# Layer norm, decay-scan projection and top-6 routed mixture of experts

A Trainium2 kernel in Tile, and a series of changes to it. Each change is traced through the code, then its result is given.

The kernel normalises 2048 tokens, transposes them through PSUM, computes router logits, and builds per-expert token tables with one-hot matmuls. A scan path projects the tokens, runs a decayed recurrence along each sequence, and writes `base_d`; float32 operands are split into high and low parts, and `mm3` sums three products. The 32 routed experts follow in order of load, with gathers and weight loads issued two experts ahead, and a shared expert then adds its output to the weighted gathers from `y_d`. A guarded block handles tokens beyond each expert's fast-path size. Tile orders all of this through data dependencies and slot reuse: each tag in pools `ep` and `psum` owns a fixed number of slots, and a slot is reused only when every access to its earlier tile is done.

## The inputs

The reference program's inputs, by name, type and shape:

~~~text
L0_attn_x: float32 [4, 512, 512]
L0_attn_W_in: float32 [512, 512]
L0_attn_W_out: float32 [512, 512]
L0_attn_decay: float32 [512]
L0_attn_bias: float32 [512]
L0_ffn_wg_router: float32 [32, 512]
L0_ffn_w_gate: float32 [32, 512, 352]
L0_ffn_w_up: float32 [32, 512, 352]
L0_ffn_w_down: float32 [32, 352, 512]
L0_ffn_ws_gate: float32 [512, 704]
L0_ffn_ws_up: float32 [512, 704]
L0_ffn_ws_down: float32 [704, 512]
~~~

## The kernel

This version passes the check below.

~~~python
from contextlib import ExitStack
import concourse.bass as bass
import concourse.tile as tile
from concourse import mybir
from concourse._compat import with_exitstack
from concourse.bass import ds
from concourse.masks import make_identity
F32 = mybir.dt.float32
F32R = mybir.dt.float32r
F16 = mybir.dt.float16
I32 = mybir.dt.int32
U32 = mybir.dt.uint32
AF = mybir.ActivationFunctionType
ALU = mybir.AluOpType
AX = mybir.AxisListType
PSUM = bass.MemoryType.PSUM
DRAM = bass.MemoryType.DRAM
P = 128
T = 2048
D = 512
KD = 4
E = 32
F = 352
FS = 704
TOPK = 6
CAP = 768
NB = 4
TB = 512
NT = 16
NPAIR = NT * TOPK
FAST = [
    364, 366, 368, 370, 372, 374, 376, 378, 380, 382, 384, 384, 384, 384, 392, 392,
    396, 398, 400, 402, 406, 408, 412, 412, 418, 422, 426, 432, 438, 444, 454, 480,
]
OFF = [sum(FAST[:r]) for r in range(E)]
NROW = sum(FAST)
ABLK = 4
SLOW = 256
CAP2 = CAP - SLOW
SBLK = CAP2 // P
assert min(FAST) >= SLOW and max(FAST) <= ABLK * P and FAST == sorted(FAST)
MAIN = 384
FCH = [(0, 128), (128, 128), (256, 96)]
WA, WT, WD = KD * 512, KD * 192, 3 * D
@with_exitstack
def moe_attn_kernel(ctx, tc, x, wmoe, watt, wrt, decay, bias, ranks, out):
    nc = tc.nc
    dram = ctx.enter_context(tc.tile_pool(name="dram", bufs=1, space=DRAM))
    xn_d = dram.tile([T, D], F32, name="xn_d")
    xth_d = dram.tile([NB, P, KD * TB], F32, name="xth_d")
    xtl_d = dram.tile([NB, P, KD * TB], F32, name="xtl_d")
    base_d = dram.tile([T, D], F32, name="base_d")
    y_d = dram.tile([NROW, D], F32, name="y_d")
    y2_d = dram.tile([E * CAP2, D], F32, name="y2_d")
    const = ctx.enter_context(tc.tile_pool(name="const", bufs=1))
    psum = ctx.enter_context(tc.tile_pool(name="psum", bufs=1, space=PSUM))
    def bank(name, tag, bufs):
        return psum.tile([P, 512], F32, name=name, tag=tag, bufs=bufs)
    def const_iota(name, shape, pattern, mult, dt=F32):
        t = const.tile(shape, dt, name=name)
        nc.gpsimd.iota(
            t, pattern, base=0, channel_multiplier=mult,
            allow_small_or_imprecise_dtypes=True,
        )
        return t
    ident = const.tile([P, P], F32, name="ident")
    make_identity(nc, ident)
    iota_b = const_iota("iota_b", [P, P], [[1, P]], 0, F16)
    iota_e = const_iota("iota_e", [P, E], [[1, E]], 0)
    tokid = const_iota("tokid", [P, NT], [[P, NT]], 1)
    idx_tab = const.tile([P, E * ABLK], I32, name="idx_tab")
    order_i = const.tile([1, E], I32, name="order_i")
    over_i = const.tile([1, 1], I32, name="over_i")
    e6 = const.tile([P, NT, TOPK], F32, name="e6")
    pos6 = const.tile([P, NT, TOPK], F32, name="pos6")
    yrow = const.tile([P, NPAIR], I32, name="yrow")
    wk = const.tile([P, NPAIR], F32, name="wk")
    yrow2 = const.tile([P, NPAIR], I32, name="yrow2")
    wk2 = const.tile([P, NPAIR], F32, name="wk2")
    def split(hi, lo, src, hi_eng=None):
        (hi_eng or nc.scalar.copy)(hi, src)
        nc.vector.tensor_tensor(lo, src, hi.bitcast(F32), ALU.subtract)
    def mm3(ps, terms):
        seq = []
        for lh, ll, rh, rl in terms:
            seq += [(lh, rh), (lh, rl), (ll, rh)]
        for i, (l, r) in enumerate(seq):
            nc.tensor.matmul(ps, l, r, start=i == 0, stop=i == len(seq) - 1)
    sm = ctx.enter_context(tc.tile_pool(name="sm", bufs=1))
    ep = ctx.enter_context(tc.tile_pool(name="ep", bufs=1))
    def t8(name, tag, dt=F32R):
        n = WA * (2 if dt == F16 else 1)
        return ep.tile([P, n], dt, name=name, tag=tag, bufs=2)
    def t6(name, tag, dt=F32R, bufs=2):
        n = WD * (2 if dt == F16 else 1)
        return ep.tile([P, n], dt, name=name, tag=tag, bufs=bufs)
    def t2(name, tag, dt=F32, bufs=2):
        return ep.tile([P, 512], dt, name=name, tag=tag, bufs=bufs)
    def four(name, tag6, tag2, bufs2):
        a, b = t6(f"{name}a", tag6), t2(f"{name}b", tag2, F32R, bufs2)
        return [a[:, 0:512], a[:, 512:1024], a[:, 1024:1536], b], (a, b)
    wr_raw = t6("wr_raw", "dr", F32, 1)[:, 0 : KD * E].rearrange("p (k e) -> p k e", e=E)
    nc.sync.dma_start(wr_raw, wrt)
    wr2 = sm.tile([P, KD, 2 * E], F32R, name="wr2")
    split(wr2[:, :, 0:E], wr2[:, :, E : 2 * E], wr_raw)
    xth, xtl, xs = [], [], []
    for j in range(4):
        xj = t2(f"x{j}", "xe", bufs=6)
        nc.sync.dma_start(xj, x[ds(j * P, P), :])
        xs.append(xj)
    for i in range(4):
        xg = t6(f"xg{i}", ("dh", "dl")[i % 2], F32).rearrange("p (t d) -> p t d", t=3)
        j = 4 + 3 * i
        nc.sync.dma_start(xg, x[ds(j * P, 3 * P), :].rearrange("(t p) d -> p t d", p=P))
        xs += [xg[:, t] for t in range(3)]
    wh, wl = [], []
    for i in range(2):
        ra, rb = t6(f"wra{i}", "dr", F32, 1), t2(f"wrb{i}", "seg")
        nc.sync.dma_start(ra, watt[i][:, 0:1536])
        nc.sync.dma_start(rb, watt[i][:, 1536:2048])
        tags = ("hh", "s") if i == 0 else ("hl", "h")
        h, ht = four(f"wah{i}", *tags, 2)
        l, lt = four(f"wal{i}", *tags, 2)
        for hi, lo, src in zip(ht, lt, (ra, rb)):
            nc.scalar.copy(hi, src)
            nc.gpsimd.tensor_tensor(lo, src, hi.bitcast(F32), ALU.subtract)
        wh.append(h)
        wl.append(l)
    logits = sm.tile([P, NT, E], F32, name="logits")
    m8 = sm.tile([P, NT, 8], F32, name="m8")
    i8 = sm.tile([P, NT, 8], U32, name="i8")
    for b in range(NB):
        mv = sm.tile([P, 4, 2], F32, name=f"mv{b}", tag="mv", bufs=2)
        for t in range(4):
            j = 4 * b + t
            st = sm.tile([P, 6], F32, name=f"st{j}", tag="st", bufs=4)
            nc.vector.bn_stats(st, xs[j])
            nc.vector.bn_aggr(mv[:, t, :], st)
        ln = sm.tile([P, 6, 4], F32, name=f"ln{b}", tag="ln", bufs=2)
        ve, sd, r0, rr, rs, nb = (ln[:, i] for i in range(6))
        nc.vector.tensor_scalar(ve, mv[:, :, 1], 1e-5, None, ALU.add)
        nc.scalar.activation(sd, ve, AF.Sqrt)
        nc.vector.reciprocal(r0, sd)
        nc.vector.tensor_tensor(rr, r0, r0, ALU.mult)
        nc.vector.tensor_tensor(rr, rr, ve, ALU.mult)
        nc.vector.tensor_scalar(rr, rr, -0.5, 1.5, ALU.mult, ALU.add)
        nc.vector.tensor_tensor(rs, r0, rr, ALU.mult)
        nc.vector.scalar_tensor_tensor(nb, mv[:, :, 0], -1.0, rs, ALU.mult, ALU.mult)
        tags = ("xh", "xl") if b < 2 else ("gh", "gl")
        xh = t8(f"xh{b}", tags[0]).rearrange("p (k t) -> p k t", k=KD)
        xl = t8(f"xl{b}", tags[1]).rearrange("p (k t) -> p k t", k=KD)
        xth.append(xh)
        xtl.append(xl)
        lg = bank(f"lg{b}", "y", 2)
        for t in range(4):
            j = 4 * b + t
            xn = t2(f"xn{j}", ("ysb", "acc")[t % 2], bufs=3)
            nc.scalar.activation(
                xn, xs[j], AF.Identity, bias=nb[:, t : t + 1], scale=rs[:, t : t + 1]
            )
            nc.sync.dma_start(xn_d[ds(j * P, P), :], xn)
            ps = bank(f"pt{j}", "xt", 2)
            for k in range(KD):
                nc.tensor.transpose(
                    ps[:, k * P : (k + 1) * P], xn[:, k * P : (k + 1) * P], ident
                )
            psv = ps.rearrange("p (k t) -> p k t", k=KD)
            tt = slice(t * P, (t + 1) * P)
            split(xh[:, :, tt], xl[:, :, tt], psv)
            for k in range(KD):
                nc.tensor.matmul(
                    lg[:, t * 64 : t * 64 + 64], xh[:, k, tt], wr2[:, k, :],
                    start=k == 0, stop=False,
                )
                nc.tensor.matmul(
                    lg[:, t * 64 : t * 64 + E], xl[:, k, tt], wr2[:, k, 0:E],
                    start=False, stop=k == KD - 1,
                )
        nc.vector.tensor_reduce(
            logits[:, 4 * b : 4 * b + 4, :],
            lg[:, 0:256].rearrange("p (t h e) -> p t e h", t=4, h=2),
            AX.X,
            ALU.add,
        )
    iota_r = t8("iota_r", "gr", F16)[:, 0 : P * 24].rearrange("p (b c) -> p b c", c=24)
    nc.gpsimd.iota(
        iota_r, [[1, P], [0, 24]], base=0, channel_multiplier=0,
        allow_small_or_imprecise_dtypes=True,
    )
    tri_i = sm.tile([P, P], F32, name="tri_i")
    nc.gpsimd.iota(
        tri_i, [[1, P]], base=0, channel_multiplier=-1,
        allow_small_or_imprecise_dtypes=True,
    )
    tri = sm.tile([P, P], F16, name="tri")
    nc.vector.tensor_scalar(tri, tri_i, 0.0, None, ALU.is_gt)
    ones = sm.tile([P, P], F16, name="ones")
    nc.vector.memset(ones, 1.0)
    pcol = sm.tile([P, 1], I32, name="pcol")
    nc.gpsimd.iota(pcol, [[0, 1]], base=0, channel_multiplier=1)
    pei = sm.tile([P, 2], I32, name="pei")
    nc.vector.tensor_single_scalar(pei[:, 0:1], pcol, E - 1, ALU.bitwise_and)
    nc.vector.tensor_single_scalar(pei[:, 1:2], pcol, 5, ALU.logical_shift_right)
    pef = sm.tile([P, 2], F32, name="pef")
    nc.vector.tensor_copy(pef, pei)
    peh = sm.tile([P, 1], F16, name="peh")
    nc.vector.tensor_copy(peh, pei[:, 0:1])
    kc_r = sm.tile([E, 1], F32, name="kc_r")
    nc.sync.dma_start(kc_r, ranks)
    def t_tr(name, dt=F32):
        return ep.tile([P, WT], dt, name=name, tag="tr", bufs=1)
    def t_sel(name):
        return t_tr(name).rearrange("p (j k e) -> p j k e", k=TOPK, e=E)
    oh = t8("oh", "gr", F16)[:, 0 : NPAIR * E].rearrange(
        "p (j k e) -> p j k e", k=TOPK, e=E
    )
    mask = sm.tile([P, NT, E], F16, name="mask")
    tot = sm.tile([P, E], F16, name="tot")
    nc.vector.memset(tot, 0.0)
    tab_ps = bank("tab_ps", "y", 2)
    for b in range(NB):
        bs_ = slice(4 * b, 4 * b + 4)
        for j in range(4 * b, 4 * b + 4):
            nc.vector.max(m8[:, j, :], logits[:, j, :])
            nc.vector.max_index(i8[:, j, :], m8[:, j, :], logits[:, j, :])
        nc.vector.tensor_copy(e6[:, bs_], i8[:, bs_, 0:TOPK])
        nc.vector.tensor_tensor(
            oh[:, bs_].rearrange("p j k e -> p (j k) e"),
            e6[:, bs_].rearrange("p j k -> p (j k)").unsqueeze(2).to_broadcast([P, 24, E]),
            iota_e.unsqueeze(1).to_broadcast([P, 24, E]),
            ALU.is_equal,
        )
        with nc.allow_low_precision("small integers"):
            nc.vector.tensor_reduce(
                mask[:, bs_], oh[:, bs_].rearrange("p j k e -> p j e k"), AX.X, ALU.add
            )
        pos_ps = bank(f"pos{b}", "y", 2)
        seq = [(slice(0, 4), ones, tot)]
        for t in range(4):
            seq.append((slice(t, t + 1), tri, mask[:, 4 * b + t]))
            if t < 3:
                seq.append((slice(t + 1, 4), ones, mask[:, 4 * b + t]))
        for i, (o, l, r) in enumerate(seq):
            n = o.stop - o.start
            nc.tensor.matmul(
                pos_ps[:, o.start * E : o.stop * E].rearrange("p (j e) -> p j e", e=E),
                l, r.unsqueeze(1).to_broadcast([P, n, E]),
                start=i == 0, stop=i == len(seq) - 1, skip_group_check=True,
            )
        with nc.allow_low_precision("small integers"):
            tb = sm.tile([P, E], F16, name=f"tb{b}", tag="tb", bufs=2)
            nc.vector.tensor_reduce(
                tb, mask[:, bs_].rearrange("p j e -> p e j"), AX.X, ALU.add
            )
            nc.vector.tensor_tensor(tot, tot, tb, ALU.add)
        sel = t_sel(f"sel{b}")
        nc.vector.tensor_tensor(
            sel, oh[:, bs_],
            pos_ps[:, 0 : 4 * E].rearrange("p (j e) -> p j e", e=E)
            .unsqueeze(2).to_broadcast([P, 4, TOPK, E]),
            ALU.mult,
        )
        nc.vector.tensor_reduce(
            pos6[:, bs_].rearrange("p j k -> p (j k)"),
            sel.rearrange("p j k e -> p (j k) e"), AX.X, ALU.add,
        )
        ci = sm.tile([P, 3, 24], I32, name=f"ci{b}", tag="ci", bufs=2)
        nc.vector.tensor_copy(ci[:, 0], pos6[:, bs_].rearrange("p j k -> p (j k)"))
        nc.vector.tensor_single_scalar(ci[:, 1], ci[:, 0], 7, ALU.logical_shift_right)
        nc.vector.tensor_single_scalar(ci[:, 2], ci[:, 0], P - 1, ALU.bitwise_and)
        cf = sm.tile([P, 24], F32, name=f"cf{b}", tag="cf", bufs=2)
        nc.vector.tensor_copy(cf, ci[:, 1])
        cab = sm.tile([P, 2, 24], F16, name=f"cab{b}", tag="cab", bufs=2)
        nc.vector.scalar_tensor_tensor(
            cab[:, 0], cf, float(E), e6[:, bs_].rearrange("p j k -> p (j k)"),
            ALU.mult, ALU.add,
        )
        nc.vector.tensor_copy(cab[:, 1], ci[:, 2])
        ohs, ohb = [], t6(f"ohb{b}", "dr", F16, 1).rearrange("p (c b) -> p c b", c=24)
        for i in range(2):
            o = t6(f"oh{i}_{b}", "g3", F16)[:, 0 : P * 24]
            o = o.rearrange("p (b c) -> p b c", c=24)
            nc.vector.tensor_tensor(
                o, iota_r, cab[:, i].unsqueeze(1).to_broadcast([P, P, 24]), ALU.is_equal
            )
            ohs.append(o)
        for t in range(4):
            j = 4 * b + t
            cs = slice(t * TOPK, (t + 1) * TOPK)
            nc.scalar.mul(
                ohb[:, cs], ohs[1].rearrange("p b c -> p c b")[:, cs], tokid[:, j : j + 1]
            )
            for k in range(TOPK):
                nc.tensor.matmul(
                    tab_ps[:, 0:P], ohs[0][:, :, t * TOPK + k], ohb[:, t * TOPK + k],
                    start=j == 0 and k == 0, stop=j == NT - 1 and k == TOPK - 1,
                )
    tabt = sm.tile([P, P], F16, name="tabt")
    nc.vector.tensor_copy(tabt, tab_ps[:, 0:P])
    tot4 = sm.tile([P, ABLK, E], F16, name="tot4")
    nc.vector.tensor_copy(tot4, tot.unsqueeze(1).to_broadcast([P, ABLK, E]))
    cnt_ps = bank("cnt_ps", "xt", 2)
    nc.tensor.matmul(
        cnt_ps[:, 0:2], tot4.rearrange("p a e -> p (a e)"), ones[:, 0:2],
        start=True, stop=False, skip_group_check=True,
    )
    nc.tensor.matmul(
        cnt_ps[:, E : 2 * E], ones, tot, start=False, stop=True, skip_group_check=True
    )
    key_c = sm.tile([P, 1], F32, name="key_c")
    nc.vector.scalar_tensor_tensor(
        key_c, pef[:, 0:1], 1.0 / 64, cnt_ps[:, 0:1], ALU.mult, ALU.add
    )
    key_f = sm.tile([P, E], F32, name="key_f")
    nc.vector.scalar_tensor_tensor(
        key_f, iota_e, 1.0 / 64, cnt_ps[:, E : 2 * E], ALU.mult, ALU.add
    )
    less = sm.tile([P, E], F32, name="less")
    nc.vector.tensor_scalar(less, key_f, key_c, None, ALU.is_lt)
    rank_c = sm.tile([P, 1], F32, name="rank_c")
    nc.vector.tensor_reduce(rank_c, less, AX.X, ALU.add)
    more = sm.tile([P, E], F16, name="more")
    nc.vector.tensor_scalar(more, key_f, key_c, None, ALU.is_gt)
    pc = sm.tile([P, 1], F32, name="pc")
    nc.vector.scalar_tensor_tensor(
        pc, rank_c, float(ABLK), pef[:, 1:2], ALU.mult, ALU.add
    )
    perm = sm.tile([P, P], F16, name="perm")
    nc.vector.tensor_scalar(perm, iota_b, pc, None, ALU.is_equal)
    rt_ps = bank("rt_ps", "xt", 2)
    nc.tensor.matmul(
        rt_ps[:, 0:P], tabt, perm, start=True, stop=False, skip_group_check=True
    )
    nc.tensor.matmul(
        rt_ps[0:E, P : P + E], peh[0:E].to_broadcast([E, E]), perm[0:E, 0:P:ABLK],
        start=False, stop=False, skip_group_check=True,
    )
    nc.tensor.matmul(
        rt_ps[:, P + E : P + 2 * E], ones[0:E], more[0:E],
        start=False, stop=True, skip_group_check=True,
    )
    nc.vector.tensor_copy(order_i, rt_ps[0:1, P : P + E])
    nc.vector.tensor_copy(idx_tab, rt_ps[:, 0:P])
    r_of = sm.tile([E, E], F32, name="r_of")
    nc.vector.tensor_scalar(
        r_of, rt_ps[0:E, P + E : P + 2 * E], pef[0:E, 0:1], None, ALU.is_equal
    )
    kc_ps = bank("kc_ps", "xt", 2)
    nc.tensor.matmul(
        kc_ps[:, 0:E], kc_r.to_broadcast([E, P]), r_of, start=True, stop=True
    )
    kc = sm.tile([P, E], F32, name="kc")
    nc.vector.tensor_copy(kc, kc_ps[:, 0:E])
    oc_i = sm.tile([1, 2, E], I32, name="oc_i")
    nc.vector.tensor_copy(oc_i[:, 0], kc[0:1])
    nc.vector.tensor_single_scalar(oc_i[:, 1], oc_i[:, 0], 511, ALU.bitwise_and)
    oc_f = sm.tile([1, E], F32, name="oc_f")
    nc.vector.tensor_copy(oc_f, oc_i[:, 1])
    over = sm.tile([1, E], F32, name="over")
    nc.vector.tensor_tensor(over, cnt_ps[0:1, E : 2 * E], oc_f, ALU.is_gt)
    over1 = sm.tile([1, 1], F32, name="over1")
    nc.vector.tensor_reduce(over1, over, AX.X, ALU.max)
    nc.vector.tensor_copy(over_i, over1)
    kc6 = sm.tile([P, NPAIR], F32, name="kc6")
    for b in range(NB):
        bs_ = slice(4 * b, 4 * b + 4)
        sel = t_sel(f"selk{b}")
        nc.gpsimd.tensor_tensor(
            sel.rearrange("p j k e -> p (j k) e"),
            oh[:, bs_].rearrange("p j k e -> p (j k) e"),
            kc.unsqueeze(1).to_broadcast([P, 24, E]),
            ALU.mult,
        )
        nc.vector.tensor_reduce(
            kc6[:, 24 * b : 24 * b + 24],
            sel.rearrange("p j k e -> p (j k) e"), AX.X, ALU.add,
        )
    oc6_t = t_tr("oc6")
    oc6 = oc6_t[:, 0 : 3 * NPAIR].bitcast(I32).rearrange("p (i c) -> p i c", i=3)
    nc.vector.tensor_copy(oc6[:, 0], kc6)
    nc.vector.tensor_single_scalar(oc6[:, 1], oc6[:, 0], 9, ALU.logical_shift_right)
    nc.vector.tensor_single_scalar(oc6[:, 2], oc6[:, 0], 511, ALU.bitwise_and)
    of6 = oc6_t[:, 3 * NPAIR : 5 * NPAIR].rearrange("p (i c) -> p i c", i=2)
    nc.vector.tensor_copy(of6, oc6[:, 1:3])
    pos, exp6 = (t.rearrange("p j k -> p (j k)") for t in (pos6, e6))
    in1 = sm.tile([P, NPAIR], F32, name="in1")
    nc.vector.tensor_tensor(in1, pos, of6[:, 1], ALU.is_lt)
    in2 = sm.tile([P, NPAIR], F32, name="in2")
    nc.vector.scalar_tensor_tensor(in2, pos, float(CAP), in1, ALU.is_lt, ALU.subtract)
    stp = sm.tile([P, NPAIR], F32, name="stp")
    nc.vector.tensor_tensor(stp, pos, in1, ALU.mult)
    nc.vector.tensor_tensor(yrow, of6[:, 0], stp, ALU.add)
    nc.vector.scalar_tensor_tensor(stp, pos, float(SLOW), in2, ALU.subtract, ALU.mult)
    nc.vector.scalar_tensor_tensor(yrow2, exp6, float(CAP2), stp, ALU.mult, ALU.add)
    sh_l = t_tr("sh_l")[:, 0 : NT * E].rearrange("p (j e) -> p j e", e=E)
    nc.vector.tensor_tensor(
        sh_l, logits, m8[:, :, 0:1].to_broadcast([P, NT, E]), ALU.subtract
    )
    ex = sh_l
    nc.scalar.activation(ex, sh_l, AF.Exp)
    zs = sm.tile([P, NT], F32, name="zs")
    nc.vector.tensor_reduce(zs, ex, AX.X, ALU.add)
    nc.vector.reciprocal(zs, zs)
    s6 = sm.tile([P, NT, TOPK], F32, name="s6")
    nc.vector.tensor_tensor(
        s6, m8[:, :, 0:TOPK], m8[:, :, 0:1].to_broadcast([P, NT, TOPK]), ALU.subtract
    )
    nc.scalar.activation(s6, s6, AF.Exp)
    nc.vector.tensor_tensor(
        s6, s6, zs.unsqueeze(2).to_broadcast([P, NT, TOPK]), ALU.mult
    )
    ws = sm.tile([P, NT], F32, name="ws")
    nc.vector.tensor_reduce(ws, s6, AX.X, ALU.add)
    nc.vector.tensor_scalar(ws, ws, 1e-20, None, ALU.add)
    nc.vector.reciprocal(ws, ws)
    nc.vector.tensor_tensor(
        s6, s6, ws.unsqueeze(2).to_broadcast([P, NT, TOPK]), ALU.mult
    )
    for w, i in ((wk, in1), (wk2, in2)):
        nc.vector.tensor_tensor(w, s6.rearrange("p j k -> p (j k)"), i, ALU.mult)
    dec = sm.tile([P, KD], F32, name="dec")
    nc.sync.dma_start(dec, decay)
    dsg = sm.tile([P, KD], F32, name="dsg")
    nc.scalar.activation(dsg, dec, AF.Sigmoid)
    dsg1 = sm.tile([P, KD], F32, name="dsg1")
    nc.vector.tensor_scalar(dsg1, dsg, -1.0, 1.0, ALU.mult, ALU.add)
    bias_b = sm.tile([P, D], F32, name="bias_b")
    nc.sync.dma_start(bias_b, bias.to_broadcast([P, D]))
    for b in range(NB):
        sth, _ = four(f"sth{b}", "dh", "xe", 6)
        stl, _ = four(f"stl{b}", "dl", "xe", 6)
        for ec in range(KD):
            es = slice(ec * P, (ec + 1) * P)
            ps = bank(f"pin{b}{ec}", "gu", 4)
            mm3(ps, [
                (wh[0][k][:, es], wl[0][k][:, es], xth[b][:, k, :], xtl[b][:, k, :])
                for k in range(KD)
            ])
            st = t2(f"seg{b}{ec}", "seg", bufs=2)
            nc.scalar.mul(st, ps, dsg1[:, ec : ec + 1])
            nc.vector.tensor_tensor_scan(
                st, dsg[:, ec : ec + 1].to_broadcast([P, TB]), st, 0.0, ALU.mult, ALU.add
            )
            nc.scalar.copy(sth[ec], st)
            nc.gpsimd.tensor_tensor(stl[ec], st, sth[ec].bitcast(F32), ALU.subtract)
        for h, d in ((xth, xth_d), (xtl, xtl_d)):
            nc.sync.dma_start(d[b], h[b].rearrange("p k t -> p (k t)").bitcast(F32))
        for t in range(4):
            j = 4 * b + t
            ts_ = slice(t * P, (t + 1) * P)
            xb = t2(f"xb{j}", "acc", bufs=3)
            nc.sync.dma_start(xb, x[ds(j * P, P), :])
            nc.gpsimd.tensor_tensor(xb, xb, bias_b, ALU.add)
            ps = bank(f"po{j}", "gu", 4)
            mm3(ps, [(sth[k][:, ts_], stl[k][:, ts_], wh[1][k], wl[1][k]) for k in range(KD)])
            nc.vector.tensor_tensor(xb, ps, xb, ALU.add)
            nc.sync.dma_start(base_d[ds(j * P, P), :], xb)
    def load_raw(r):
        if r < E:
            reg = nc.sync.value_load(order_i[0:1, r : r + 1], min_val=0, max_val=E - 1)
            src = wmoe[ds(reg, 1), :, :].rearrange("o p f -> (o p) f")
        else:
            src = wmoe[r]
        ar = t8(f"ar{r}", "gr", F32)
        tr = ep.tile([P, WT], F32, name=f"tr{r}", tag="tr", bufs=1)
        dr = t6(f"dr{r}", "dr", F32, 1)
        nc.sync.dma_start(ar, src[:, 0:WA])
        nc.sync.dma_start(tr, src[:, WA : WA + WT])
        nc.sync.dma_start(dr, src[:, WA + WT :])
        return ar, tr, dr
    def split_main(r, ar, dr):
        gh, gl = t8(f"gh{r}", "gh"), t8(f"gl{r}", "gl")
        for i in range(2):
            s = slice(i * WA // 2, (i + 1) * WA // 2)
            split(gh[:, s], gl[:, s], ar[:, s])
        dh, dl = t6(f"dh{r}", "dh"), t6(f"dl{r}", "dl")
        for i in range(2):
            s = slice(i * WD // 2, (i + 1) * WD // 2)
            split(dh[:, s], dl[:, s], dr[:, s])
        return gh, gl, dh, dl
    def load_expert(r):
        ar, tr, dr = load_raw(r)
        gh, gl, dh, dl = split_main(r, ar, dr)
        g3 = t6(f"g3_{r}", "g3")
        v = g3.rearrange("p (k c m) -> p k c m", k=KD, c=3)
        tv = tr.rearrange("p (k w m) -> p k w m", k=KD, w=2)
        nc.scalar.copy(v[:, :, 0:3:2, 0:96], tv)
        nc.vector.tensor_tensor(
            v[:, :, 1, 0:96], tv[:, :, 0], v[:, :, 0, 0:96].bitcast(F32), ALU.subtract
        )
        nc.vector.tensor_tensor(
            v[:, :, :, 96:128],
            tv[:, :, 1].rearrange("p k (c m) -> p k c m", c=3),
            v[:, :, 2, 0:96].bitcast(F32).rearrange("p k (c m) -> p k c m", c=3),
            ALU.subtract,
        )
        return (
            gh.rearrange("p (k f) -> p k f", k=KD), gl.rearrange("p (k f) -> p k f", k=KD),
            v, dh.rearrange("p (c d) -> p c d", c=3), dl.rearrange("p (c d) -> p c d", c=3),
        )
    def blocks(r):
        n = FAST[r]
        return [(a * P, min(P, n - a * P)) for a in range((n + P - 1) // P)]
    def gather(r):
        xe = []
        for a, (s0, m) in enumerate(blocks(r)):
            xg = t2(f"xe{r}_{a}", "xe", bufs=6)
            c = r * ABLK + a
            nc.gpsimd.indirect_dma_start(
                out=xg[:m], out_offset=None, in_=xn_d[:, :],
                in_offset=bass.IndirectOffsetOnAxis(ap=idx_tab[:m, c : c + 1], axis=0),
                bounds_check=T - 1, oob_is_err=False,
            )
            xe.append(xg)
        return xe
    def turn(r, xe):
        n = FAST[r]
        xh = t8(f"exh{r}", "xh").rearrange("p (k t) -> p k t", k=KD)
        xl = t8(f"exl{r}", "xl").rearrange("p (k t) -> p k t", k=KD)
        for k in range(KD):
            ps = bank(f"ext{r}_{k}", "xt", 2)
            for (s0, m), xg in zip(blocks(r), xe):
                nc.tensor.transpose(
                    ps[:, s0 : s0 + m], xg[:m, k * P : (k + 1) * P], ident[:m, :m]
                )
            split(xh[:, k, :n], xl[:, k, :n], ps[:, :n])
        return xh, xl
    htail = [const.tile([P, 3, P], F32R, name=f"htail{i}") for i in range(2)]
    for h in htail:
        nc.vector.memset(h.bitcast(F32), 0.0)
    def has_tail(n):
        return MAIN < n <= MAIN + 64
    def expert_up(r, w, xt):
        n = FAST[r]
        gh, gl, g3, _, _ = w
        xh, xl = xt
        hh = t6(f"hh{r}", "hh").rearrange("p (c t) -> p c t", c=3)
        hl = t6(f"hl{r}", "hl").rearrange("p (c t) -> p c t", c=3)
        ht = htail[r % 2]
        nm = MAIN if has_tail(n) else n
        for c, (f0, fm) in enumerate(FCH):
            s = t2(f"s{r}_{c}", "s")[:fm, :n]
            h = t2(f"h{r}_{c}", "h")
            if c < 2:
                ps = []
                for i in range(2):
                    p_ = bank(f"eg{r}_{c}_{i}", "gu", 4)
                    fs = slice(i * 256 + f0, i * 256 + f0 + P)
                    mm3(p_[:, :n], [
                        (gh[:, k, fs], gl[:, k, fs], xh[:, k, :n], xl[:, k, :n])
                        for k in range(KD)
                    ])
                    ps.append(p_[:, :n])
                nc.scalar.activation(s, ps[0], AF.Silu)
                h = h[:, :n]
                nc.vector.tensor_tensor(h, s, ps[1], ALU.mult)
            else:
                ps = []
                for i in range(3):
                    p_ = bank(f"eg{r}_{c}_{i}", "gu", 4)[:, :n]
                    for k in range(KD):
                        nc.tensor.matmul(
                            p_, g3[:, k, i], xh[:, k, :n],
                            start=k == 0, stop=i == 1 and k == KD - 1,
                        )
                        if i != 1:
                            nc.tensor.matmul(
                                p_, g3[:, k, i], xl[:, k, :n], start=False, stop=k == KD - 1
                            )
                    ps.append(p_)
                nc.scalar.copy(h[0:32, :n], ps[0][96:128])
                nc.scalar.copy(s, ps[1][0:96])
                nc.vector.tensor_tensor(s, s, ps[0][0:96], ALU.add)
                nc.scalar.copy(h[32:64, :n], ps[1][96:128])
                nc.scalar.activation(s, s, AF.Silu)
                nc.scalar.copy(h[64:96, :n], ps[2][96:128])
                h = h[0:96, :n]
                nc.vector.tensor_tensor(h, h, ps[2][0:96], ALU.add)
                nc.vector.tensor_tensor(h, h, s, ALU.mult)
            split(hh[:fm, c, :nm], hl[:fm, c, :nm], h[:, :nm])
            if nm < n:
                split(ht[:fm, c, : n - nm], ht[:fm, c, 64 : 64 + n - nm], h[:, nm:n])
        return hh, hl, ht
    def expert_down(r, w, hs):
        n = FAST[r]
        dh, dl = w[3:]
        hh, hl, ht = hs
        for a, (s0, m) in enumerate(blocks(r)):
            ps = bank(f"ey{r}_{a}", "y", 2)
            ysb = t2(f"ysb{r}_{a}", "ysb", bufs=3)
            if s0 == MAIN and has_tail(n):
                i = 0
                for c, (f0, fm) in enumerate(FCH):
                    for d in (dh, dl):
                        nc.tensor.matmul(
                            ps, ht[:fm, c], d[:fm, c], start=i == 0, stop=i == 5
                        )
                        i += 1
                nc.scalar.copy(ysb[:m], ps[64 : 64 + m])
                nc.vector.tensor_tensor(ysb[:m], ysb[:m], ps[:m], ALU.add)
            else:
                sl = slice(s0, s0 + m)
                mm3(ps[:m], [
                    (hh[:fm, c, sl], hl[:fm, c, sl], dh[:fm, c], dl[:fm, c])
                    for c, (f0, fm) in enumerate(FCH)
                ])
                nc.scalar.copy(ysb[:m], ps[:m])
            nc.scalar.dma_start(y_d[ds(OFF[r] + s0, m), :], ysb[:m])
    ws, xes, xts = {}, {}, {}
    for r in range(2):
        xes[r] = gather(r)
        ws[r] = load_expert(r)
        if r == 0:
            xts[r] = turn(r, xes[r])
    for r in range(E):
        hs = expert_up(r, ws[r], xts[r])
        if r + 1 < E:
            xts[r + 1] = turn(r + 1, xes[r + 1])
        if r + 2 < E:
            xes[r + 2] = gather(r + 2)
            ws[r + 2] = load_expert(r + 2)
        expert_down(r, ws[r], hs)
    gsh, gsl = t6("gsh", "g3"), t6("gsl", "g3")
    sw = []
    for i in range(2):
        ar, tr, dr = load_raw(E + i)
        sw.append(split_main(E + i, ar, dr))
        s = slice(i * WT, (i + 1) * WT)
        split(gsh[:, s], gsl[:, s], tr)
    def ws_gu(i, k, f):
        q = (11 * k + f) * P
        if q < 2 * WA:
            return sw[q // WA][i][:, q % WA : q % WA + P]
        return (gsh, gsl)[i][:, q - 2 * WA : q - 2 * WA + P]
    def ws_d(i, c):
        return sw[c // 3][2 + i][:, c % 3 * D : (c % 3 + 1) * D]
    for b in range(NB):
        xh, xl = (
            t8(f"s{n}{b}", n).rearrange("p (k t) -> p k t", k=KD) for n in ("xh", "xl")
        )
        nc.sync.dma_start(xh.rearrange("p k t -> p (k t)").bitcast(F32), xth_d[b])
        nc.sync.dma_start(xl.rearrange("p k t -> p (k t)").bitcast(F32), xtl_d[b])
        hhs, hls = (
            [t6(f"s{n}{b}_{i}", n).rearrange("p (c t) -> p c t", c=3) for i in range(2)]
            for n in ("hh", "hl")
        )
        def shared_mm(name, f):
            ps = bank(name, "gu", 4)
            mm3(ps, [(ws_gu(0, k, f), ws_gu(1, k, f), xh[:, k], xl[:, k]) for k in range(KD)])
            return ps
        for c in range(5):
            pg = shared_mm(f"sg{b}_{c}", c)
            pu = shared_mm(f"su{b}_{c}", 5 + c)
            s, h = t2(f"ss{b}_{c}", "s"), t2(f"sh{b}_{c}", "h")
            nc.scalar.activation(s, pg, AF.Silu)
            nc.vector.tensor_tensor(h, s, pu, ALU.mult)
            split(hhs[c // 3][:, c % 3], hls[c // 3][:, c % 3], h)
        ps = shared_mm(f"sgu{b}", 10)
        H = slice(64, 128)
        s, h = t2(f"ss{b}_5", "s"), t2(f"sh{b}_5", "h")
        nc.scalar.activation(s[H], ps[0:64], AF.Silu)
        nc.vector.tensor_tensor(h[H], s[H], ps[H], ALU.mult)
        hst, hsl = hhs[1][:, 2], hls[1][:, 2]
        nc.scalar.copy(hst[0:64], h[H])
        nc.scalar.copy(hsl[H], h[H])
        nc.vector.tensor_tensor(hst[H], h[H], hsl[H].bitcast(F32), ALU.subtract)
        for t in range(4):
            j = 4 * b + t
            sl = slice(t * P, (t + 1) * P)
            acc = t2(f"acc{j}", "acc", bufs=3)
            nc.sync.dma_start(acc, base_d[ds(j * P, P), :])
            for k in range(TOPK):
                c = j * TOPK + k
                yg = t2(f"yg{c}", "xe", bufs=6)
                nc.gpsimd.indirect_dma_start(
                    out=yg, out_offset=None, in_=y_d[:, :],
                    in_offset=bass.IndirectOffsetOnAxis(ap=yrow[:, c : c + 1], axis=0),
                    bounds_check=NROW - 1, oob_is_err=False,
                )
                nc.vector.scalar_tensor_tensor(
                    acc, yg, wk[:, c : c + 1], acc, ALU.mult, ALU.add
                )
            ps = bank(f"sy{j}", "y", 2)
            seq = []
            for c in range(5):
                hh_, hl_ = hhs[c // 3][:, c % 3, sl], hls[c // 3][:, c % 3, sl]
                seq += [(hh_, ws_d(0, c)), (hh_, ws_d(1, c)), (hl_, ws_d(0, c))]
            seq += [(hst[:, sl], ws_d(0, 5)), (hst[0:64, sl], ws_d(1, 5)[0:64])]
            for i, (l, rr_) in enumerate(seq):
                nc.tensor.matmul(ps, l, rr_, start=i == 0, stop=i == len(seq) - 1)
            osb = t2(f"osb{j}", "ysb", bufs=3)
            nc.vector.tensor_tensor(osb, ps, acc, ALU.add)
            nc.scalar.dma_start(out[ds(j * P, P), :], osb)
    with tc.tile_pool(name="gp", bufs=1) as gp:
        flag = nc.values_load(over_i[0:1, 0:1], min_val=0, max_val=1)
        with tc.If(flag > 0):
            pi = ep.tile([P, 512], I32, name="pi", tag="seg", bufs=2)[:, 0 : 3 * NPAIR].rearrange("p (i c) -> p i c", i=3)
            nc.vector.tensor_copy(pi[:, 0], pos6.rearrange("p j k -> p (j k)"))
            nc.vector.tensor_single_scalar(pi[:, 1], pi[:, 0], 7, ALU.logical_shift_right)
            nc.vector.tensor_single_scalar(pi[:, 2], pi[:, 0], P - 1, ALU.bitwise_and)
            pf = t2("pf", "seg")[:, 0 : 2 * NPAIR].rearrange("p (i c) -> p i c", i=2)
            nc.vector.tensor_copy(pf, pi[:, 1:3])
            nc.vector.tensor_scalar(
                pf[:, 0], pf[:, 0], float(SLOW // P), float(E), ALU.subtract, ALU.mult
            )
            nc.vector.tensor_tensor(
                pf[:, 0], pf[:, 0], e6.rearrange("p j k -> p (j k)"), ALU.add
            )
            tab2_ps = bank("tab2_ps", "y", 2)
            for c in range(NPAIR):
                j = c // TOPK
                oa = gp.tile([P, SBLK * E], F16, name=f"goa{c}", tag="goa")
                nc.vector.tensor_scalar(
                    oa, iota_b[:, 0 : SBLK * E], pf[:, 0, c : c + 1], tokid[:, j : j + 1],
                    ALU.is_equal, ALU.mult,
                )
                ob = gp.tile([P, P], F16, name=f"gob{c}", tag="gob")
                nc.vector.tensor_scalar(
                    ob, iota_b, pf[:, 1, c : c + 1], None, ALU.is_equal
                )
                nc.tensor.matmul(
                    tab2_ps[:, 0 : SBLK * E], ob, oa, start=c == 0, stop=c == NPAIR - 1
                )
            tab2 = gp.tile([P, SBLK * E], I32, name="tab2")
            nc.vector.tensor_copy(tab2, tab2_ps[:, 0 : SBLK * E])
            with tc.For_i(0, E) as r:
                src = wmoe[ds(r, 1), :, :].rearrange("o p f -> (o p) f")
                gw = ep.tile([P, WA], F32, name="gw", tag="gr", bufs=2)
                nc.sync.dma_start(gw, src[:, 0:WA])
                tw = ep.tile([P, WT], F32, name="tw", tag="tr", bufs=1)
                nc.sync.dma_start(tw, src[:, WA : WA + WT])
                gw = gw.rearrange("p (k f) -> p k f", k=KD)
                tw = tw.rearrange("p (k f) -> p k f", k=KD)
                dw = ep.tile([P, WD], F32, name="dw", tag="dr", bufs=1)
                nc.sync.dma_start(dw, src[:, WA + WT :])
                dw = dw.rearrange("p (c d) -> p c d", c=3)
                for a in range(SBLK):
                    ix = gp.tile([P, 1], I32, name=f"ix{a}", tag="ix")
                    nc.vector.tensor_copy(ix, tab2[:, ds(r + a * E, 1)])
                    xg = t2(f"gx{a}", "xe", bufs=6)
                    nc.gpsimd.indirect_dma_start(
                        out=xg, out_offset=None, in_=xn_d[:, :],
                        in_offset=bass.IndirectOffsetOnAxis(ap=ix[:, 0:1], axis=0),
                        bounds_check=T - 1, oob_is_err=False,
                    )
                    ps = bank(f"gxt{a}", "xt", 2)
                    for k in range(KD):
                        ks = slice(k * P, (k + 1) * P)
                        nc.tensor.transpose(ps[:, ks], xg[:, ks], ident)
                    xt = t2(f"gxs{a}", "acc", bufs=3).rearrange("p (k t) -> p k t", k=KD)
                    nc.vector.tensor_copy(xt.rearrange("p k t -> p (k t)"), ps)
                    h = t2(f"gh{a}", "h").rearrange("p (c t) -> p c t", t=P)
                    for c, (f0, fm) in enumerate(FCH):
                        pgu = []
                        for w in range(2):
                            pw = bank(f"gg{a}_{c}_{w}", "gu", 4)
                            for k in range(KD):
                                nc.tensor.matmul(
                                    pw[:fm, :P],
                                    gw[:, k, w * 256 + f0 : w * 256 + f0 + fm]
                                    if c < 2
                                    else tw[:, k, w * 96 : w * 96 + 96],
                                    xt[:, k, :],
                                    start=k == 0, stop=k == KD - 1,
                                )
                            pgu.append(pw)
                        s = t2(f"gs{a}_{c}", "xe", bufs=6)[:, :P]
                        nc.scalar.activation(s[:fm], pgu[0][:fm, :P], AF.Silu)
                        nc.vector.tensor_tensor(
                            h[:fm, c, :], s[:fm], pgu[1][:fm, :P], ALU.mult
                        )
                    py = bank(f"gy{a}", "y", 2)
                    for c, (f0, fm) in enumerate(FCH):
                        nc.tensor.matmul(
                            py, h[:fm, c, :], dw[:fm, c, :], start=c == 0, stop=c == 2
                        )
                    ysb = t2(f"gysb{a}", "xe", bufs=6)
                    nc.scalar.copy(ysb, py)
                    nc.sync.dma_start(
                        y2_d[ds(r * CAP2 + a * P, P), :], ysb
                    )
            for j in range(NT):
                acc = t2(f"gacc{j}", "acc", bufs=3)
                nc.sync.dma_start(acc, out[ds(j * P, P), :])
                for k in range(TOPK):
                    c = j * TOPK + k
                    yg = t2(f"gyg{c}", "xe", bufs=6)
                    nc.gpsimd.indirect_dma_start(
                        out=yg, out_offset=None, in_=y2_d[:, :],
                        in_offset=bass.IndirectOffsetOnAxis(ap=yrow2[:, c : c + 1], axis=0),
                        bounds_check=E * CAP2 - 1, oob_is_err=False,
                    )
                    nc.vector.scalar_tensor_tensor(
                        acc, yg, wk2[:, c : c + 1], acc, ALU.mult, ALU.add
                    )
                nc.sync.dma_start(out[ds(j * P, P), :], acc)
def kernel(**inputs):
    import numpy as np
    import concourse.bacc as bacc
    from concourse.bass_utils import run_bass_kernel_spmd
    g = {k: np.asarray(v) for k, v in inputs.items()}
    def rows(a, n):
        return a.reshape(*a.shape[:-2], n, P, a.shape[-1]).swapaxes(-3, -2)
    wmoe = np.zeros((E + 2, P, WA + WT + WD), np.float32)
    wg, wu, wd = g["L0_ffn_w_gate"], g["L0_ffn_w_up"], g["L0_ffn_w_down"]
    for c0, f in ((0, slice(0, 256)), (WA, slice(256, F))):
        w = rows(np.concatenate([wg[:, :, f], wu[:, :, f]], -1), KD).reshape(E, P, -1)
        wmoe[:E, :, c0 : c0 + w.shape[-1]] = w
    dn = np.zeros((E, P, 3, D), np.float32)
    for c, (f0, fm) in enumerate(FCH):
        dn[:, :fm, c] = wd[:, f0 : f0 + fm]
    wmoe[:E, :, WA + WT :] = dn.reshape(E, P, WD)
    sg, su, sd = g["L0_ffn_ws_gate"], g["L0_ffn_ws_up"], g["L0_ffn_ws_down"]
    sgu = rows(np.concatenate([sg[:, :640], su[:, :640], sg[:, 640:], su[:, 640:]], -1), KD)
    sgu = sgu.reshape(P, 2 * (WA + WT))
    for i in range(2):
        wmoe[E + i, :, :WA] = sgu[:, i * WA : (i + 1) * WA]
        wmoe[E + i, :, WA : WA + WT] = sgu[:, 2 * WA + i * WT : 2 * WA + (i + 1) * WT]
    sdn = wmoe[E:, :, WA + WT :].reshape(2, P, 3, D)
    sdn[0] = rows(sd[:384], 3)
    sdn[1, :, :2] = rows(sd[384:640], 2)
    sdn[1, :64, 2] = sd[640:]
    sdn[1, 64:, 2] = sd[640:]
    wmoe[E:, :, WA + WT :] = sdn.reshape(2, P, WD)
    arrays = {
        "x": np.ascontiguousarray(g["L0_attn_x"].reshape(T, D)),
        "wmoe": wmoe,
        "watt": np.ascontiguousarray(
            np.stack([rows(g["L0_attn_W_in"].T, KD), rows(g["L0_attn_W_out"].T, KD)]).reshape(2, P, KD * D)
        ),
        "wrt": np.ascontiguousarray(rows(g["L0_ffn_wg_router"].T, KD)),
        "decay": np.ascontiguousarray(g["L0_attn_decay"].reshape(KD, P).T),
        "bias": np.ascontiguousarray(g["L0_attn_bias"].reshape(1, D)),
        "ranks": np.array([[512 * o + n] for o, n in zip(OFF, FAST)], np.float32),
    }
    nc = bacc.Bacc("TRN2", target_bir_lowering=False, num_devices=1)
    args = [
        nc.dram_tensor(n, a.shape, mybir.dt.from_np(a.dtype), kind="ExternalInput").ap()
        for n, a in arrays.items()
    ]
    out = nc.dram_tensor("out", (T, D), F32, kind="ExternalOutput").ap()
    with tile.TileContext(nc) as tc:
        moe_attn_kernel(tc, *args, out)
    r = run_bass_kernel_spmd(nc, [arrays], core_ids=[0])
    return r.results[0]["out"].reshape(4, 512, 512)
~~~

## The check

Each version is built for the chip and then run in the instruction-level simulator with its race detector on. The run must end, and the outputs must be finite and agree with the reference within bounds. A version can fail by a data race (a PSUM bank conflict among them), a semaphore race, a deadlock, NaN or inf, wrong values, a read of memory that it has not written, or a refusal by the build. The simulator fills memory that was never written with NaN and refuses most reads of bytes that still belong to an earlier tile. Tile gives a tile its slot at its first write; tiles of one tag take their slots in the order in which the code first writes them, while other ready work may be reordered; a deadlock over slots is found when the kernel is built.

## Change 1, to the kernel above

~~~diff
--- before.py
+++ after.py
@@ -159,7 +159,7 @@
                 xn, xs[j], AF.Identity, bias=nb[:, t : t + 1], scale=rs[:, t : t + 1]
             )
             nc.sync.dma_start(xn_d[ds(j * P, P), :], xn)
-            ps = bank(f"pt{j}", "xt", 2)
+            ps = bank(f"pt{j}", *(("xt", 2), ("gu", 4))[t % 2])
             for k in range(KD):
                 nc.tensor.transpose(
                     ps[:, k * P : (k + 1) * P], xn[:, k * P : (k + 1) * P], ident
@@ -207,17 +207,16 @@
     nc.vector.tensor_copy(peh, pei[:, 0:1])
     kc_r = sm.tile([E, 1], F32, name="kc_r")
     nc.sync.dma_start(kc_r, ranks)
-    def t_tr(name, dt=F32):
-        return ep.tile([P, WT], dt, name=name, tag="tr", bufs=1)
     def t_sel(name):
-        return t_tr(name).rearrange("p (j k e) -> p j k e", k=TOPK, e=E)
+        t = ep.tile([P, WT], F32, name=name, tag="tr", bufs=1)
+        return t.rearrange("p (j k e) -> p j k e", k=TOPK, e=E)
     oh = t8("oh", "gr", F16)[:, 0 : NPAIR * E].rearrange(
         "p (j k e) -> p j k e", k=TOPK, e=E
     )
     mask = sm.tile([P, NT, E], F16, name="mask")
     tot = sm.tile([P, E], F16, name="tot")
     nc.vector.memset(tot, 0.0)
-    tab_ps = bank("tab_ps", "y", 2)
+    tab_ps = bank("tab_ps", "gu", 4)
     for b in range(NB):
         bs_ = slice(4 * b, 4 * b + 4)
         for j in range(4 * b, 4 * b + 4):
@@ -375,12 +374,11 @@
             kc6[:, 24 * b : 24 * b + 24],
             sel.rearrange("p j k e -> p (j k) e"), AX.X, ALU.add,
         )
-    oc6_t = t_tr("oc6")
-    oc6 = oc6_t[:, 0 : 3 * NPAIR].bitcast(I32).rearrange("p (i c) -> p i c", i=3)
+    oc6 = ep.tile([P, 512], I32, name="oc6", tag="seg", bufs=2)[:, 0 : 3 * NPAIR].rearrange("p (i c) -> p i c", i=3)
     nc.vector.tensor_copy(oc6[:, 0], kc6)
     nc.vector.tensor_single_scalar(oc6[:, 1], oc6[:, 0], 9, ALU.logical_shift_right)
     nc.vector.tensor_single_scalar(oc6[:, 2], oc6[:, 0], 511, ALU.bitwise_and)
-    of6 = oc6_t[:, 3 * NPAIR : 5 * NPAIR].rearrange("p (i c) -> p i c", i=2)
+    of6 = t2("of6", "seg")[:, 0 : 2 * NPAIR].rearrange("p (i c) -> p i c", i=2)
     nc.vector.tensor_copy(of6, oc6[:, 1:3])
     pos, exp6 = (t.rearrange("p j k -> p (j k)") for t in (pos6, e6))
     in1 = sm.tile([P, NPAIR], F32, name="in1")
@@ -392,7 +390,7 @@
     nc.vector.tensor_tensor(yrow, of6[:, 0], stp, ALU.add)
     nc.vector.scalar_tensor_tensor(stp, pos, float(SLOW), in2, ALU.subtract, ALU.mult)
     nc.vector.scalar_tensor_tensor(yrow2, exp6, float(CAP2), stp, ALU.mult, ALU.add)
-    sh_l = t_tr("sh_l")[:, 0 : NT * E].rearrange("p (j e) -> p j e", e=E)
+    sh_l = t2("sh_l", "seg").rearrange("p (j e) -> p j e", e=E)
     nc.vector.tensor_tensor(
         sh_l, logits, m8[:, :, 0:1].to_broadcast([P, NT, E]), ALU.subtract
     )
@@ -451,7 +449,7 @@
             xb = t2(f"xb{j}", "acc", bufs=3)
             nc.sync.dma_start(xb, x[ds(j * P, P), :])
             nc.gpsimd.tensor_tensor(xb, xb, bias_b, ALU.add)
-            ps = bank(f"po{j}", "gu", 4)
+            ps = bank(f"po{j}", "y", 2)
             mm3(ps, [(sth[k][:, ts_], stl[k][:, ts_], wh[1][k], wl[1][k]) for k in range(KD)])
             nc.vector.tensor_tensor(xb, ps, xb, ALU.add)
             nc.sync.dma_start(base_d[ds(j * P, P), :], xb)
~~~

The change puts odd `pt` tiles and `tab_ps` under tag `gu`, the `po` tiles under `y`, and `oc6`, `of6` and `sh_l` in two-slot tag `seg`. Two things are to be checked: whether `tab_ps` keeps its own bank from its first matmul until `tabt` is copied, and whether the last read of `oc6` can finish before `sh_l` needs a `seg` slot.

`bank` makes tiles of 512 float32 columns, 2048 bytes a partition. The Trainium skill's page "PSUM — Partial Sum Buffer" gives eight 2 KiB banks, and tags `xt`, `y` and `gu` take 2 + 2 + 4. The eight odd `pt` tiles precede `tab_ps` in `gu`, and each is released when `split` has read `psv`. `tab_ps` gets a slot at its `start=j == 0 and k == 0` matmul and holds it through 96 matmuls, until `nc.vector.tensor_copy(tabt, tab_ps[:, 0:P])`. A `pin` tile can take only the other three banks meanwhile, and the matmuls on `tab_ps` need no further `gu` slot. The bank stays its own. The `po` tiles follow `lg` and `pos` in `y`, each drained by the add into `xb`.

In `seg`, `wrb0` and `wrb1` are freed by their copies and subtracts. `oc6` and `of6` then fill the two slots together, so `nc.vector.tensor_copy(of6, oc6[:, 1:3])` has both operands placed. It is the last read of `oc6`, and it frees a slot for `sh_l`, whose 16 × 32 values fill 512 columns exactly.

Verdict: it passes the check.

Result: the version passed the check.

## Change 2, to the kernel above

~~~diff
--- before.py
+++ after.py
@@ -380,7 +380,7 @@
     nc.vector.tensor_copy(oc6[:, 0], kc6)
     nc.vector.tensor_single_scalar(oc6[:, 1], oc6[:, 0], 9, ALU.logical_shift_right)
     nc.vector.tensor_single_scalar(oc6[:, 2], oc6[:, 0], 511, ALU.bitwise_and)
-    of6 = oc6_t[:, 3 * NPAIR : 5 * NPAIR].rearrange("p (i c) -> p i c", i=2)
+    of6 = t_tr("of6")[:, 0 : 2 * NPAIR].rearrange("p (i c) -> p i c", i=2)
     nc.vector.tensor_copy(of6, oc6[:, 1:3])
     pos, exp6 = (t.rearrange("p j k -> p (j k)") for t in (pos6, e6))
     in1 = sm.tile([P, NPAIR], F32, name="in1")
~~~

The change makes `of6` a tile of its own under tag `tr`, where it was a slice of `oc6_t`. Two things are to be checked: whether the last read of `oc6_t` can finish before the first write of `of6` needs the single `tr` slot, and whether the reads of `of6` by `in1` and `yrow` come before the first write of `sh_l`.

`t_tr` allocates under `tag="tr", bufs=1`, so one `tr` tile can be live. `oc6_t` takes that slot at `nc.vector.tensor_copy(oc6[:, 0], kc6)`, and the shift and the mask fill the other two planes. The next access, `nc.vector.tensor_copy(of6, oc6[:, 1:3])`, reads `oc6_t` for the last time and is also the first write of `of6`. This one instruction needs two `tr` tiles live against one slot.

The circle closes in three steps. The copy cannot start until `of6` has the slot. The slot is free only when `oc6_t` is released. `oc6_t` is released only after all its accesses, and this copy is one of them.

`in1` reads `of6[:, 1]` and `yrow` reads `of6[:, 0]`, both before the subtract that first writes `sh_l`, so their order is sound but never reached. `yrow` feeds the final gathers, and the experts' `tr` tiles come behind `of6` in the tag, so the final gathers and the expert stage both stall. The build stops on a slot deadlock.

Verdict: it deadlocks.

Result: the version deadlocked.

~~~text
DeadlockException: Deadlock detected!
Tile of6_891 (needed by I-892, InstTensorCopy from kernel.py::384) is waiting for a slot of tag 'tr' of pool 'ep' (bufs=1); all of that tag's slots are held by oc6_887.
Tile acc3_9050 (needed by I-9051, InstDMACopy from kernel.py::671) is waiting for a slot of tag 'acc' of pool 'ep' (bufs=3); all of that tag's slots are held by acc0_8891, acc1_8944, acc2_8997.
Tile exh2_1953 (needed by I-1959, InstTensorCopy from kernel.py::81) is waiting for a slot of tag 'xh' of pool 'ep' (bufs=2); all of that tag's slots are held by exh0_1574, exh1_1744.
Tile ext2_2_1967 (needed by I-1968, InstMatmult from kernel.py::523) is waiting for a slot of tag 'xt' of pool 'psum' (bufs=2); all of that tag's slots are held by ext2_0_1955, ext2_1_1961.
[cut]
~~~

## Change 3, on top of change 1

~~~diff
--- before.py
+++ after.py
@@ -207,9 +207,10 @@
     nc.vector.tensor_copy(peh, pei[:, 0:1])
     kc_r = sm.tile([E, 1], F32, name="kc_r")
     nc.sync.dma_start(kc_r, ranks)
+    def t_tr(name, dt=F32):
+        return ep.tile([P, WT], dt, name=name, tag="tr", bufs=1)
     def t_sel(name):
-        t = ep.tile([P, WT], F32, name=name, tag="tr", bufs=1)
-        return t.rearrange("p (j k e) -> p j k e", k=TOPK, e=E)
+        return t_tr(name).rearrange("p (j k e) -> p j k e", k=TOPK, e=E)
     oh = t8("oh", "gr", F16)[:, 0 : NPAIR * E].rearrange(
         "p (j k e) -> p j k e", k=TOPK, e=E
     )
@@ -425,7 +426,7 @@
     bias_b = sm.tile([P, D], F32, name="bias_b")
     nc.sync.dma_start(bias_b, bias.to_broadcast([P, D]))
     for b in range(NB):
-        sth, _ = four(f"sth{b}", "dh", "xe", 6)
+        sth, _ = four(f"sth{b}", "dh", "ysb", 3)
         stl, _ = four(f"stl{b}", "dl", "xe", 6)
         for ec in range(KD):
             es = slice(ec * P, (ec + 1) * P)
~~~

The change restores `t_tr` as the helper under `t_sel` and moves the fourth part of each `sth` from tag `xe` to tag `ysb`. Two things are to be checked: whether `t_sel` still yields tiles of the same shape, type and tag, and whether each `ysb` slot is released by its earlier `xn` or `sth` tile before the next tile there is written.

`t_tr(name, dt=F32)` returns `ep.tile([P, WT], dt, name=name, tag="tr", bufs=1)`, and `t_sel` calls it without a type. The tile is still 768 float32 columns, viewed as 4 × 6 × 32, in the single `tr` slot. `oc6`, `of6` and `sh_l` stay in `seg` as in the version it starts from, so `tr` gains no user and the helper changes nothing.

`ysb` has three slots of 2048 bytes. Eight `xn` tiles, those with even `t`, come first in the tag. Each is read by the store to `xn_d` and by four transposes into an `xt` bank that `split` drains; none of this needs another `ysb` slot, so all eight are released.

The fourth part of `sth` has the same size in `F32R`. It is written by `nc.scalar.copy(sth[ec], st)` at `ec` 3 and read by the subtract into `stl[ec]` and by the block's four `po` groups, which end in `y` banks. Three blocks fill three slots, and the fourth reuses one after an earlier block's `po` groups, which do not depend on it. The experts' `ysb` tiles follow later in the tag.

Verdict: it passes the check.

Result: the version passed the check.

## Change 4, on top of change 3

~~~diff
--- before.py
+++ after.py
@@ -159,7 +159,7 @@
                 xn, xs[j], AF.Identity, bias=nb[:, t : t + 1], scale=rs[:, t : t + 1]
             )
             nc.sync.dma_start(xn_d[ds(j * P, P), :], xn)
-            ps = bank(f"pt{j}", *(("xt", 2), ("gu", 4))[t % 2])
+            ps = bank(f"pt{j}", "xt", 2)
             for k in range(KD):
                 nc.tensor.transpose(
                     ps[:, k * P : (k + 1) * P], xn[:, k * P : (k + 1) * P], ident
@@ -375,7 +375,8 @@
             kc6[:, 24 * b : 24 * b + 24],
             sel.rearrange("p j k e -> p (j k) e"), AX.X, ALU.add,
         )
-    oc6 = ep.tile([P, 512], I32, name="oc6", tag="seg", bufs=2)[:, 0 : 3 * NPAIR].rearrange("p (i c) -> p i c", i=3)
+    oc6_t = t_tr("oc6")
+    oc6 = oc6_t[:, 0 : 3 * NPAIR].bitcast(I32).rearrange("p (i c) -> p i c", i=3)
     nc.vector.tensor_copy(oc6[:, 0], kc6)
     nc.vector.tensor_single_scalar(oc6[:, 1], oc6[:, 0], 9, ALU.logical_shift_right)
     nc.vector.tensor_single_scalar(oc6[:, 2], oc6[:, 0], 511, ALU.bitwise_and)
@@ -450,7 +451,7 @@
             xb = t2(f"xb{j}", "acc", bufs=3)
             nc.sync.dma_start(xb, x[ds(j * P, P), :])
             nc.gpsimd.tensor_tensor(xb, xb, bias_b, ALU.add)
-            ps = bank(f"po{j}", "y", 2)
+            ps = bank(f"po{j}", "gu", 4)
             mm3(ps, [(sth[k][:, ts_], stl[k][:, ts_], wh[1][k], wl[1][k]) for k in range(KD)])
             nc.vector.tensor_tensor(xb, ps, xb, ALU.add)
             nc.sync.dma_start(base_d[ds(j * P, P), :], xb)
~~~

The change returns all `pt` tiles to tag `xt` and the `po` tiles to `gu`, and places `oc6` in a `tr` tile while `of6` stays in `seg`. Two things are to be checked: whether the `pin` and `po` tiles can rotate through the four `gu` banks that `tab_ps` also uses, and whether the last `sel` tile is read before `oc6_t` is first written.

With every `pt` tile in `xt`, `tab_ps` is the first `gu` tile. It holds one of four banks until `tabt` is copied. The `pin` tiles come after it and can take three banks; their `nc.scalar.mul(st, ps, dsg1[:, ec : ec + 1])` needs a `seg` slot, and those tiles stand behind `of6` and `sh_l`. `of6` depends in turn on `oc6`, `kc6`, `kc`, `r_of`, `rt_ps`, `tabt` and `tab_ps`. Nothing after `tab_ps` in that chain uses `gu`, since `cnt_ps`, `rt_ps` and `kc_ps` are in `xt`, so waiting `pin` tiles cannot block it. Each `po` group reads parts made from `pin` tiles earlier in the tag, and its add into `xb` frees the bank. The rotation proceeds.

`selk3` is last read by the `tensor_reduce` that writes columns 72 to 95 of `kc6`. The first write of `oc6_t` is `nc.vector.tensor_copy(oc6[:, 0], kc6)`, which reads all 96 columns, so that reduce precedes it and the one `tr` slot is free. The last read of `oc6_t` writes `of6` in `seg`, where `wrb0` and `wrb1` have freed both slots.

Verdict: it passes the check.

Result: the version passed the check.

## Change 5, to the kernel above

~~~diff
--- before.py
+++ after.py
@@ -375,12 +375,11 @@
             kc6[:, 24 * b : 24 * b + 24],
             sel.rearrange("p j k e -> p (j k) e"), AX.X, ALU.add,
         )
-    oc6_t = t_tr("oc6")
-    oc6 = oc6_t[:, 0 : 3 * NPAIR].bitcast(I32).rearrange("p (i c) -> p i c", i=3)
+    oc6 = t_tr("oc6", I32)[:, 0 : 3 * NPAIR].rearrange("p (i c) -> p i c", i=3)
     nc.vector.tensor_copy(oc6[:, 0], kc6)
     nc.vector.tensor_single_scalar(oc6[:, 1], oc6[:, 0], 9, ALU.logical_shift_right)
     nc.vector.tensor_single_scalar(oc6[:, 2], oc6[:, 0], 511, ALU.bitwise_and)
-    of6 = oc6_t[:, 3 * NPAIR : 5 * NPAIR].rearrange("p (i c) -> p i c", i=2)
+    of6 = t_tr("of6")[:, 0 : 2 * NPAIR].rearrange("p (i c) -> p i c", i=2)
     nc.vector.tensor_copy(of6, oc6[:, 1:3])
     pos, exp6 = (t.rearrange("p j k -> p (j k)") for t in (pos6, e6))
     in1 = sm.tile([P, NPAIR], F32, name="in1")
~~~

The change allocates `oc6` directly as an `I32` tile under tag `tr` and gives `of6` a separate tile under the same tag. Two things are to be checked: whether an `I32` tile of `WT` columns gives `oc6` the same bytes as the former bitcast view, and whether the last read of `oc6` can finish before `of6` needs the one `tr` slot.

`t_tr("oc6", I32)` passes its type to `ep.tile([P, WT], dt, ...)`: 768 columns of four bytes, 3072 bytes a partition. The slice `0 : 3 * NPAIR` takes the first 288 columns, 1152 bytes, viewed as three planes of 96. A float32 view of those columns bitcast to `I32` covers the same bytes, so the integers in the three planes are unaffected.

`tr` has `bufs=1`. `oc6` holds the slot from `nc.vector.tensor_copy(oc6[:, 0], kc6)`, and the shift and mask write planes 1 and 2. Then `nc.vector.tensor_copy(of6, oc6[:, 1:3])` reads both planes and makes the first write of `of6`, now a second `tr` tile. Both must be live during that instruction: two tiles against one slot.

The copy waits for a slot for `of6`. The slot waits for the release of `oc6`. That release waits for every access to `oc6`, whose last one is this same copy. No other instruction can break the circle, and `in1`, `yrow`, `sh_l` and the experts' `tr` loads all stand behind it, so the build ends in a slot deadlock.

Verdict: it deadlocks.

Result: the version deadlocked.

~~~text
DeadlockException: Deadlock detected!
Tile of6_891 (needed by I-892, InstTensorCopy from kernel.py::383) is waiting for a slot of tag 'tr' of pool 'ep' (bufs=1); all of that tag's slots are held by oc6_887.
Tile acc3_9050 (needed by I-9051, InstDMACopy from kernel.py::670) is waiting for a slot of tag 'acc' of pool 'ep' (bufs=3); all of that tag's slots are held by acc0_8891, acc1_8944, acc2_8997.
Tile exh2_1953 (needed by I-1959, InstTensorCopy from kernel.py::81) is waiting for a slot of tag 'xh' of pool 'ep' (bufs=2); all of that tag's slots are held by exh0_1574, exh1_1744.
Tile ext2_2_1967 (needed by I-1968, InstMatmult from kernel.py::522) is waiting for a slot of tag 'xt' of pool 'psum' (bufs=2); all of that tag's slots are held by ext2_0_1955, ext2_1_1961.
[cut]
~~~
